# A change to a kernel

A Trainium2 kernel in Tile for eight cores. Each change is traced through the code before it is run; then its result is given, and at the end why.

## The reference

~~~python
import numpy as np
import jax
import jax.numpy as jnp
def _softmax(x, axis=-1):
    return jax.nn.softmax(x, axis=axis)
def _gelu(x):
    return jax.nn.gelu(x, approximate=True)
def _silu(x):
    return jax.nn.silu(x)
def _sigmoid(x):
    return jax.nn.sigmoid(x)
def _layernorm(x, axis=-1, eps=1e-05):
    m = jnp.mean(x, axis=axis, keepdims=True)
    v = jnp.var(x, axis=axis, keepdims=True)
    return (x - m) / jnp.sqrt(v + eps)
def _scatter_add(tgt, idx, src, axis=0):
    return tgt.at[idx].add(src)
def _segment_sum(src, seg, n):
    return jax.ops.segment_sum(src, seg, n)
kernel_name = 'mk_macaron_d1_jaxref_r8_1ba0fc'
def setup_float32(seed: int=0):
    np.random.seed(seed)
    _w = jnp.asarray
    def _L0_attn_setup():
        import jax, jax.numpy as jnp
        import numpy as np
        DIM = 128
        HEADS = 16
        DIM_HEAD = 64
        INNER = HEADS * DIM_HEAD
        EPS = 1e-10
        def safe_softmax(s):
            m = jnp.max(s, axis=-1, keepdims=True)
            e = jnp.exp(s - m)
            return e / (jnp.sum(e, axis=-1, keepdims=True) + EPS)
        key = jax.random.key(0)
        ks = jax.random.split(key, 6)
        B, N = (4, 256)
        x = jax.random.normal(ks[0], (B, N, DIM), dtype=jnp.float32)
        s_in = 1.0 / np.sqrt(DIM)
        s_inner = 1.0 / np.sqrt(INNER)
        Wq = jax.random.uniform(ks[1], (INNER, DIM), jnp.float32, -s_in, s_in)
        Wk = jax.random.uniform(ks[2], (INNER, DIM), jnp.float32, -s_in, s_in)
        Wv = jax.random.uniform(ks[3], (INNER, DIM), jnp.float32, -s_in, s_in)
        Wo = jax.random.uniform(ks[4], (DIM, INNER), jnp.float32, -s_inner, s_inner)
        bo = jax.random.uniform(ks[5], (DIM,), jnp.float32, -s_inner, s_inner)
        return {'x': x, 'Wq': Wq, 'Wk': Wk, 'Wv': Wv, 'Wo': Wo, 'bo': bo}
    _L0_attn_in = _L0_attn_setup()
    def _L0_ffn_setup():
        import jax, jax.numpy as jnp
        import numpy as np
        TOP_K = 8
        key = jax.random.key(0)
        k0, k1, k2, k3, k4 = jax.random.split(key, 5)
        B, S, D, E, F = (4, 256, 128, 64, 96)
        scale = 0.02
        return {'hidden_states': jax.random.normal(k0, (B, S, D), dtype=jnp.float32), 'gate_w': jax.random.normal(k1, (E, D), dtype=jnp.float32) * scale, 'gate_proj': jax.random.normal(k2, (E, D, F), dtype=jnp.float32) * scale, 'up_proj': jax.random.normal(k3, (E, D, F), dtype=jnp.float32) * scale, 'down_proj': jax.random.normal(k4, (E, F, D), dtype=jnp.float32) * scale}
    _L0_ffn_in = _L0_ffn_setup()
    _d = {'L0_attn_x': _L0_attn_in['x'], 'L0_attn_Wq': _L0_attn_in['Wq'], 'L0_attn_Wk': _L0_attn_in['Wk'], 'L0_attn_Wv': _L0_attn_in['Wv'], 'L0_attn_Wo': _L0_attn_in['Wo'], 'L0_attn_bo': _L0_attn_in['bo'], 'L0_ffn_gate_w': _L0_ffn_in['gate_w'], 'L0_ffn_gate_proj': _L0_ffn_in['gate_proj'], 'L0_ffn_up_proj': _L0_ffn_in['up_proj'], 'L0_ffn_down_proj': _L0_ffn_in['down_proj']}
    _x0 = _d['L0_attn_x']
    _d['L0_attn_x'] = jax.random.normal(jax.random.fold_in(jax.random.key(0), 1), (16, 256, 128), dtype=_x0.dtype)
    del _x0
    return _d
def reference_float32(L0_attn_x, L0_attn_Wq, L0_attn_Wk, L0_attn_Wv, L0_attn_Wo, L0_attn_bo, L0_ffn_gate_w, L0_ffn_gate_proj, L0_ffn_up_proj, L0_ffn_down_proj):
    def _L0_attn_ref(x, Wq, Wk, Wv, Wo, bo):
        import jax, jax.numpy as jnp
        import numpy as np
        DIM = 128
        HEADS = 16
        DIM_HEAD = 64
        INNER = HEADS * DIM_HEAD
        EPS = 1e-10
        def safe_softmax(s):
            m = jnp.max(s, axis=-1, keepdims=True)
            e = jnp.exp(s - m)
            return e / (jnp.sum(e, axis=-1, keepdims=True) + EPS)
        B, N, _ = x.shape
        scale = DIM_HEAD ** (-0.5)
        def split_heads(t):
            return t.reshape(B, N, HEADS, DIM_HEAD).transpose(0, 2, 1, 3)
        q = split_heads(x @ Wq.T)
        k = split_heads(x @ Wk.T)
        v = split_heads(x @ Wv.T)
        sim = jnp.einsum('bhid,bhjd->bhij', q, k) * scale
        attn = safe_softmax(sim)
        out = jnp.einsum('bhij,bhjd->bhid', attn, v)
        out = out.transpose(0, 2, 1, 3).reshape(B, N, INNER)
        return out @ Wo.T + bo
    def _L0_ffn_ref(hidden_states, gate_w, gate_proj, up_proj, down_proj):
        import jax, jax.numpy as jnp
        import numpy as np
        TOP_K = 8
        B, S, D = hidden_states.shape
        E = gate_w.shape[0]
        x = hidden_states.reshape(-1, D)
        T = x.shape[0]
        logits = x @ gate_w.T
        probs = jax.nn.softmax(logits, axis=-1)
        top_w, top_i = jax.lax.top_k(probs, TOP_K)
        top_w = top_w / jnp.sum(top_w, axis=-1, keepdims=True)
        cw = jnp.zeros((T, E), dtype=x.dtype).at[jnp.arange(T)[:, None], top_i].add(top_w)
        def step(acc, params):
            wg, wu, wd, w_e = params
            h = jax.nn.silu(x @ wg) * (x @ wu)
            return (acc + h @ wd * w_e[:, None], None)
        acc0 = jnp.zeros_like(x)
        out, _ = jax.lax.scan(step, acc0, (gate_proj, up_proj, down_proj, cw.T))
        return out.reshape(B, S, D)
    x = L0_attn_x
    x = x + 0.5 * _L0_ffn_ref(_layernorm(x, axis=-1), L0_ffn_gate_w, L0_ffn_gate_proj, L0_ffn_up_proj, L0_ffn_down_proj)
    x = x + _L0_attn_ref(_layernorm(x, axis=-1), L0_attn_Wq, L0_attn_Wk, L0_attn_Wv, L0_attn_Wo, L0_attn_bo)
    x = x + 0.5 * _L0_ffn_ref(_layernorm(x, axis=-1), L0_ffn_gate_w, L0_ffn_gate_proj, L0_ffn_up_proj, L0_ffn_down_proj)
    return x
_drawn_inputs = setup_float32
def setup_float32(seed=0):
    import zlib
    import numpy as np
    out = dict(_drawn_inputs(seed))
    spreads = {}
    factors = {'L0_attn_Wq': 4.633,
     'L0_attn_Wk': 4.598,
     'L0_attn_bo': 2.804,
     'L0_ffn_gate_w': 8.0,
     'L0_ffn_gate_proj': 8.0,
     'L0_ffn_up_proj': 8.0,
     'L0_ffn_down_proj': 8.0}
    for name, (base, spread) in spreads.items():
        noise = np.random.default_rng([zlib.crc32(name.encode()), seed]).standard_normal(out[name].shape)
        drawn = base * np.exp(spread * noise) if base else spread * noise
        out[name] = jnp.asarray(drawn.astype(out[name].dtype))
    for name, factor in factors.items():
        out[name] = (out[name] * factor).astype(out[name].dtype)
    return out
def setup_inputs():
    return {k: jnp.asarray(v).astype(jnp.bfloat16) for k, v in setup_float32(0).items()}
def reference(**inputs):
    out = reference_float32(**{k: v.astype(jnp.float32) for k, v in inputs.items()})
    return jax.tree.map(lambda v: v.astype(jnp.bfloat16), out)
~~~

## The kernel

This version passes the check below.

~~~python
from concourse import mybir
import concourse.bass as bass
from concourse.masks import make_identity
ACT = mybir.ActivationFunctionType
ALU = mybir.AluOpType
AX = mybir.AxisListType
ET = mybir.EngineType
BF = mybir.dt.bfloat16
F32 = mybir.dt.float32
PSUM = bass.MemoryType.PSUM
NCORES = 8
E, F, D = 64, 96, 128
NJ, NC3 = 16, 3
LN_EPS = 1e-5
SM_EPS = 1e-10
def input_shard_spec():
    return {"L0_attn_x": (("core_a", "core_b", "hbm"), None, None)}
def kernel(tc, ins, outs):
    nc = tc.nc
    out = outs[0][:, :, :]
    ins = {k: v[tuple(slice(None) for _ in v.shape)] for k, v in ins.items()}
    x_in = ins["L0_attn_x"]
    wg_in = ins["L0_ffn_gate_proj"]
    wu_in = ins["L0_ffn_up_proj"]
    wd_in = ins["L0_ffn_down_proj"]
    with (
        tc.sbuf_pool(name="const", bufs=1) as cp,
        tc.sbuf_pool(name="work", bufs=2) as wp,
        tc.tile_pool(name="psA", bufs=6, space=PSUM) as psA,
        tc.tile_pool(name="psY", bufs=2, space=PSUM) as psY,
        tc.manual_schedule(),
    ):
        def spdma(out, in_):
            return nc.sync.dma_start(out=out, in_=in_)
        xb = cp.tile([128, 2, 2, D], BF, name="xb")
        for b in range(2):
            spdma(xb[:, b], x_in[b].rearrange("(p c) d -> p c d", c=2))
        gwn = cp.tile([E, D], BF, name="gwn")
        spdma(gwn[:], ins["L0_ffn_gate_w"][:, :])
        wg = cp.tile([128, E * F], BF, name="wg")
        wu = cp.tile([128, E * F], BF, name="wu")
        wd = cp.tile([128, NJ, NC3 * D], BF, name="wd")
        wd_v = wd_in.rearrange("e f d -> (e f d)").rearrange("(j p q) -> p j q", p=128, q=NC3 * D)
        def load_gu(e0, e1):
            for w, src in ((wg, wg_in), (wu, wu_in)):
                spdma(w[:, e0 * F:e1 * F].rearrange("p (e f) -> p e f", f=F),
                      src[e0:e1].rearrange("e d f -> d e f"))
        def load_d(j0, j1):
            spdma(wd[:, j0:j1], wd_v[:, j0:j1])
        load_gu(0, 4)
        load_gu(4, 12)
        load_gu(12, 24)
        load_gu(24, 32)
        load_d(0, 8)
        warm = cp.tile([128, 1], F32, name="warm")
        nc.vector.memset(warm[:], 0.0)
        nc.scalar.activation(warm[:], warm[:], ACT.Silu)
        id32 = cp.tile([128, 128], F32, name="id32")
        make_identity(nc, id32[:])
        idb = cp.tile([128, 128], BF, name="idb")
        nc.scalar.copy(idb[:], id32[:])
        mhalf = cp.tile([128, 1], F32, name="mhalf")
        nc.vector.memset(mhalf[:], -0.5)
        ones1 = cp.tile([1, 128], BF, name="ones1")
        nc.vector.memset(ones1[:], 1.0)
        vt = [cp.tile([128, 2, 16, 65], BF, name=f"v{b}") for b in range(2)]
        for b in range(2):
            nc.gpsimd.memset(vt[b][:, :, :, 64:65], 1.0)
        gwT = cp.tile([128, E], F32, name="gwT")
        def flat(ap):
            return ap.rearrange("p a t -> p (a t)")
        def layernorm(x, xh, C):
            st = wp.tile([128, C, 6], F32, name=f"st{C}")
            mv = wp.tile([128, C, 2], F32, name=f"mv{C}")
            for c in range(C):
                nc.vector.bn_stats(st[:, c], x[:, c])
            for c in range(C):
                nc.vector.bn_aggr(mv[:, c], st[:, c])
            yield
            rs = wp.tile([128, C], F32, name=f"rs{C}")
            nc.vector.tensor_scalar(rs[:], mv[:, :, 1], LN_EPS, None, ALU.add)
            for k in range(0, C, 2):
                nc.gpsimd.tensor_tensor(out=rs[:, k:k + 2], in0=rs[:, k:k + 2], in1=mhalf[:].to_broadcast([128, 2]),
                                        op=ALU.pow)
            yield
            for c in range(C):
                nc.vector.tensor_scalar(xh[:, c], x[:, c], mv[:, c, 0:1], rs[:, c:c + 1], ALU.subtract, ALU.mult)
        def route_x(x, xT, C, box):
            xh = wp.tile([128, C, D], F32, name=f"xh{C}")
            yield from layernorm(x, xh, C)
            yield
            xT32 = wp.tile([128, C, 128], F32, name=f"xT32{C}")
            for k in range(0, C, 2):
                pt = psA.tile([128, 2, 128], F32, name="pt", tag="a")
                for c in range(2):
                    nc.tensor.transpose(pt[:, c], xh[:, k + c], id32[:])
                nc.scalar.copy(xT[:, 128 * k:128 * k + 256], flat(pt[:]))
                nc.vector.tensor_copy(xT32[:, k:k + 2], pt[:])
            box.append(xT32)
        def route_w(xT32, C, tagn, wb_aps, exp=False):
            pl = psA.tile([128, C, E], F32, name="pl", tag="a")
            for c in range(C):
                nc.tensor.matmul(pl[:, c], lhsT=xT32[:, c], rhs=gwT[:], start=True, stop=True)
            lg = wp.tile([128, C, E], F32, name=f"lg{C}")
            nc.vector.tensor_copy(lg[:], pl[:])
            m8 = wp.tile([128, C, 8], F32, name=f"m8{C}")
            lr = wp.tile([128, C, E], F32, name=f"lr{C}")
            nm = wp.tile([128, C], F32, name=f"nm{C}")
            th = wp.tile([128, C, E], F32, name=f"th{C}")
            ee = wp.tile([128, C, E], F32, name=f"ee{C}")
            yield
            for c in range(C):
                nc.vector.max(m8[:, c], lg[:, c])
            nc.vector.tensor_scalar(nm[:], m8[:, :, 0], -1.0 if exp else -0.5, None, ALU.mult)
            for c in range(C):
                nc.scalar.activation(th[:, c], lg[:, c], ACT.Exp if exp else ACT.Tanh, bias=nm[:, c:c + 1],
                                     scale=1.0 if exp else 0.5)
                nc.vector.match_replace(lr[:, c], m8[:, c], lg[:, c], -3.0e38)
            nc.vector.tensor_tensor(out=lr[:], in0=lr[:], in1=lg[:], op=ALU.not_equal)
            yield
            if exp:
                nc.vector.tensor_tensor(out=ee[:], in0=th[:], in1=lr[:], op=ALU.mult)
            else:
                nc.vector.tensor_scalar(lg[:], th[:], -1.0, 1.0, ALU.mult, ALU.add)
                nc.vector.scalar_tensor_tensor(ee[:], th[:], 1.0, lr[:], ALU.add, ALU.mult)
                for k in range(0, C, 2):
                    nc.vector.reciprocal(lg[:, k:k + 2], lg[:, k:k + 2])
                    yield
                nc.vector.tensor_tensor(out=ee[:], in0=ee[:], in1=lg[:], op=ALU.mult)
            sm = wp.tile([128, C], F32, name=f"sm{C}")
            nc.vector.tensor_reduce(out=sm[:], in_=ee[:], axis=AX.X, op=ALU.add)
            nc.vector.reciprocal(sm[:], sm[:])
            cw = wp.tile([128, C, E], BF, name=f"cw{C}")
            for c in range(C):
                nc.vector.tensor_scalar(cw[:, c], ee[:, c], sm[:, c:c + 1], 0.5, ALU.mult, ALU.mult)
            yield
            pc = psA.tile([E, C, 128], BF, name="pc", tag="a")
            for c in range(C):
                nc.tensor.transpose(pc[:, c], cw[:, c], idb[:])
            cwT = wp.tile([E, C * 128], BF, name=f"cwT{C}")
            nc.vector.tensor_copy(cwT[:], flat(pc[:]))
            dr = nc.dram_tensor(f"cw_{tagn}", [E, C * 128], BF)
            spdma(dr[:, :], cwT[:])
            for k, wb in enumerate(wb_aps):
                for i in range(4):
                    spdma(wb[32 * i:32 * i + 32],
                          dr[i::4, 256 * k:256 * k + 256].unsqueeze(0).to_broadcast([32, NJ, 256]))
        wgv = wg[:].rearrange("p (j i c) -> p j c i", c=NC3, i=128)
        wuv = wu[:].rearrange("p (j i c) -> p j c i", c=NC3, i=128)
        def ffn(units, xT, wb, y, hsched, dve_units, done):
            N = len(units)
            dsched, pool_t = {}, 0.0
            for n in sorted(hsched):
                for v in hsched[n]:
                    pool_t = max(pool_t, n + 0.3)
                    if v not in dve_units:
                        pool_t += 0.7 * (2 if v % 4 == 0 else 1)
                    dsched.setdefault(int(pool_t) + 1, []).append(v)
            sus, hs = {}, {}
            last = max(max(dsched), N - 1)
            for n in range(last + 1):
                downs = []
                for v in dsched.get(n, []):
                    j, b = units[v]
                    for i in range(2):
                        jj, bb = (j, i) if b is None else (2 * j + i, b)
                        for c3 in range(NC3):
                            for t in range(2):
                                downs.append((v, i, jj, bb, c3, t))
                if n < N:
                    sus[n] = wp.tile([128, 6, 256], BF, name="su", bufs=9)
                for m in range(3):
                    if n < N:
                        j, b = units[n]
                        g = psA.tile([128, 512], F32, name="g", tag="a")
                        u = psA.tile([128, 512], F32, name="u", tag="a")
                        for w, p in ((wgv, g), (wuv, u)):
                            if b is None:
                                nc.tensor.matmul(p[:], lhsT=w[:, j, m], rhs=xT[:], start=True, stop=True)
                            else:
                                for k in range(2):
                                    q = 2 * m + k
                                    nc.tensor.matmul(p[:, 256 * k:256 * k + 256], lhsT=w[:, 2 * j + q // 3, q % 3],
                                                     rhs=xT[:, 256 * b:256 * b + 256], start=True, stop=True)
                        s = wp.tile([128, 512], BF, name="s", bufs=4)
                        nc.scalar.activation(s[:], g[:], ACT.Silu)
                        so = flat(sus[n][:, 2 * m:2 * m + 2])
                        if m == 2:
                            ub = wp.tile([128, 512], BF, name="ub", bufs=3)
                            nc.scalar.copy(ub[:], u[:])
                            nc.vector.tensor_mul(so, s[:], ub[:])
                        else:
                            nc.vector.tensor_mul(so, s[:], u[:])
                    if m == 0:
                        for v in hsched.get(n, []):
                            j, b = units[v]
                            for i in range(2):
                                jj, bb = (j, i) if b is None else (2 * j + i, b)
                                sv = sus[v][:, i::2] if b is None else sus[v][:, 3 * i:3 * i + 3]
                                h = wp.tile([128, 3, 256], BF, name="h", bufs=10)
                                pool = (i == 0 or v % 4 == 0) and v not in dve_units
                                (nc.gpsimd if pool else nc.vector).tensor_mul(
                                    h[:], sv, wb[:, bb, jj].unsqueeze(1).to_broadcast([128, 3, 256]))
                                hs[v, i] = h
                            del sus[v]
                    k = (len(downs) * m) // 3
                    for v, i, jj, bb, c3, t in downs[(len(downs) * m) // 3:(len(downs) * (m + 1)) // 3]:
                        nc.tensor.matmul(
                            y[bb][:, t], lhsT=hs[v, i][:, c3, 128 * t:128 * t + 128],
                            rhs=wd[:, jj, c3 * D:c3 * D + D],
                            start=(jj == 0 and c3 == 0 and t == 0),
                            stop=(jj == NJ - 1 and c3 == NC3 - 1), skip_group_check=True)
                        if jj == NJ - 1 and c3 == NC3 - 1 and t == 1:
                            done(bb)
                    yield
        wnat, wT = {}, {}
        def load_attn_weights():
            for n in ("q", "k", "v"):
                wnat[n] = cp.tile([128, 8, D], BF, name=f"wn{n}")
                spdma(wnat[n][:], ins[f"L0_attn_W{n}"].rearrange("(a p) d -> p a d", p=128))
            wnat["o"] = cp.tile([128, 8, D], BF, name="wno")
            spdma(wnat["o"][:], ins["L0_attn_Wo"].rearrange("p (a d) -> p a d", d=D))
            bo2 = cp.tile([1, 2, D], BF, name="bo2")
            for c in range(2):
                spdma(bo2[:, c], ins["L0_attn_bo"].unsqueeze(0))
            return bo2
        def prep_attn_weights():
            for n in ("q", "k", "v", "o"):
                wT[n] = cp.tile([128, 8, D], BF, name=f"wT{n}")
                for hf in range(2):
                    p = psA.tile([128, 4, D], BF, name="pw", tag="a")
                    for a in range(4):
                        nc.tensor.transpose(p[:, a], wnat[n][:, 4 * hf + a], idb[:])
                    if n == "q":
                        nc.scalar.mul(wT[n][:, 4 * hf:4 * hf + 4], p[:], 0.125)
                    else:
                        nc.scalar.copy(wT[n][:, 4 * hf:4 * hf + 4], p[:])
                    yield
        rl = cp.tile([128, 2, 8, 2, 2], F32, name="rl")
        class Attn:
            def __init__(self, b):
                self.b = b
                self.qk, self.pe, self.o, self.oT = {}, {}, {}, {}
            def pre(self, x):
                b = self.b
                xh = wp.tile([128, 2, D], BF, name="xhb")
                yield from layernorm(x, xh, 2)
                yield
                pt = psA.tile([128, 2, 128], BF, name="pta", tag="a")
                for c in range(2):
                    nc.tensor.transpose(pt[:, c], xh[:, c], idb[:])
                self.xT = wp.tile([128, 256], BF, name="xTa")
                nc.vector.tensor_copy(self.xT[:], flat(pt[:]))
                yield
                for hp in range(2):
                    self.proj(hp)
                    yield
                for c in range(2):
                    for hf in range(2):
                        self.vproj(c, hf)
                        yield
                self.bias()
                for hp in range(2, 8):
                    self.proj(hp)
                    yield
            def vproj(self, c, hf):
                pv = psA.tile([128, 8, 64], F32, name="pv", tag="a")
                nc.tensor.matmul(flat(pv[:]), lhsT=self.xT[:, 128 * c:128 * c + 128],
                                 rhs=flat(wT["v"][:, 4 * hf:4 * hf + 4]), start=True, stop=True)
                nc.scalar.copy(vt[self.b][:, c, 8 * hf:8 * hf + 8, 0:64], pv[:])
            def bias(self):
                self.po = psY.tile([128, 2, D], F32, name="po", tag="y")
                nc.tensor.matmul(flat(self.po[:]), lhsT=ones1[:], rhs=flat(bo2[:]),
                                 start=True, stop=False, skip_group_check=True)
            def proj(self, hp):
                pqk = psA.tile([128, 2, 256], F32, name="pqk", tag="a")
                nc.tensor.matmul(pqk[:, 0], lhsT=wT["q"][:, hp], rhs=self.xT[:], start=True, stop=True)
                nc.tensor.matmul(pqk[:, 1], lhsT=wT["k"][:, hp], rhs=self.xT[:], start=True, stop=True)
                qk = wp.tile([128, 2, 256], BF, name="qk", bufs=16)
                nc.vector.tensor_copy(qk[:], pqk[:])
                self.qk[hp] = qk
            def scores(self, hp):
                qk = self.qk.pop(hp)
                ss = [psA.tile([128, 2, 256], F32, name=f"s{h}", tag="a") for h in "ab"]
                for kc in range(2):
                    for hh, s in enumerate(ss):
                        r = slice(64 * hh, 64 * hh + 64)
                        nc.tensor.matmul(s[:, kc], lhsT=qk[r, 1, 128 * kc:128 * kc + 128], rhs=qk[r, 0],
                                         start=True, stop=True)
                pe = wp.tile([128, 2, 2, 256], BF, name="pe", bufs=4)
                for hh, s in enumerate(ss):
                    nc.scalar.activation(pe[:, hh], s[:], ACT.Exp)
                self.pe[hp] = pe
            def av(self, hp):
                pe = self.pe.pop(hp)
                pav = psA.tile([128, 2, 2, 65], F32, name="pav", tag="a")
                for hh in range(2):
                    for qc in range(2):
                        for kc in range(2):
                            nc.tensor.matmul(pav[:, qc, hh], lhsT=pe[:, hh, kc, 128 * qc:128 * qc + 128],
                                             rhs=vt[self.b][:, kc, 2 * hp + hh], start=(kc == 0), stop=(kc == 1))
                r = rl[:, self.b, hp].unsqueeze(3)
                nc.vector.tensor_scalar(r, pav[:, :, :, 64:65], SM_EPS, None, ALU.add)
                nc.vector.reciprocal(r, r)
                o = wp.tile([128, 2, 2, 64], BF, name="o", bufs=4)
                nc.vector.tensor_mul(o[:], pav[:, :, :, 0:64], r.to_broadcast([128, 2, 2, 64]))
                self.o[hp] = o
            def outt(self, hp):
                o = self.o.pop(hp)
                pot = psA.tile([128, 2, 128], BF, name="pot", tag="a")
                for qc in range(2):
                    nc.tensor.transpose(pot[:, qc], o[:, qc].rearrange("p h d -> p (h d)"), idb[:])
                oT = wp.tile([128, 2, 128], BF, name="oT", bufs=4)
                nc.scalar.copy(oT[:], pot[:])
                self.oT[hp] = oT
            def outp(self, hp):
                oT = self.oT.pop(hp)
                for qc in range(2):
                    nc.tensor.matmul(self.po[:, qc], lhsT=oT[:, qc], rhs=wT["o"][:, hp],
                                     start=False, stop=(hp == 7), skip_group_check=True)
        x1 = cp.tile([128, 2, 2, D], F32, name="x1")
        x2 = cp.tile([128, 2, 2, D], F32, name="x2")
        x3 = cp.tile([128, 2, 2, D], BF, name="x3")
        every = cp.tile([128, 8, 2 * 2 * D], BF, name="every")
        xTs = [cp.tile([128, 512], BF, name=f"xT{i}") for i in range(2)]
        wbs = [cp.tile([128, 2, NJ, 256], BF, name="wb")] * 2
        jobs = []
        def drive(main, starts={}):
            for k, _ in enumerate(main):
                for f in starts.get(k, []):
                    jobs.append(f())
                for g in list(jobs):
                    if next(g, jobs) is jobs:
                        jobs.remove(g)
        box = []
        for _ in route_x(xb[:].rearrange("p b c d -> p (b c) d"), xTs[0], 4, box):
            pass
        def start():
            pg = psA.tile([128, E], BF, name="pg", tag="a")
            nc.tensor.transpose(pg[:], gwn[:], idb[:E, :E])
            nc.vector.tensor_copy(gwT[:], pg[:])
            yield from route_w(box[0], 4, "a", [wbs[0][:, b] for b in range(2)])
        def loads():
            load_gu(32, 44)
            load_gu(44, 56)
            load_d(8, 16)
            load_gu(56, 64)
            return
            yield
        bo2 = None
        def aloads():
            nonlocal bo2
            bo2 = load_attn_weights()
            yield
        att = [Attn(b) for b in range(2)]
        def done1(b):
            nc.vector.tensor_add(x1[:, b], y1[b][:], xb[:, b])
            jobs.append(att[b].pre(x1[:, b]))
        y1 = [psY.tile([128, 2, D], F32, name="y", tag="y") for _ in range(2)]
        units1 = [(j, None) for j in range(6)] + [(j, 0) for j in range(3, 8)] + [(j, 1) for j in range(3, 8)]
        hs1 = {6: [0], 7: [1, 2], 8: [3, 4], 9: [5, 6], 10: [7, 8], 11: [9, 10], 12: [11], 13: [12], 14: [13], 15: [14],
               16: [15]}
        drive(ffn(units1, xTs[0], wbs[0], y1, hs1, (2, 6, 10, 14, 15), done1),
              {0: [start], 7: [loads], 9: [aloads], 30: [prep_attn_weights]})
        def route2(b):
            nc.vector.tensor_add(x2[:, b], att[b].po[:], x1[:, b])
            bx = []
            yield from route_x(x2[:, b], xTs[1][:, 256 * b:256 * b + 256], 2, bx)
            yield
            yield from route_w(bx[0], 2, f"b{b}", [wbs[1][:, b]], exp=(b == 0))
        seq = [(b, hp) for b in range(2) for hp in range(8)]
        def astep(i):
            if i < len(seq):
                att[seq[i][0]].scores(seq[i][1])
            if 1 <= i <= len(seq):
                att[seq[i - 1][0]].av(seq[i - 1][1])
            if 3 <= i < len(seq) + 3:
                att[seq[i - 3][0]].outt(seq[i - 3][1])
            if i >= 4:
                att[seq[i - 4][0]].outp(seq[i - 4][1])
                if seq[i - 4][1] == 7:
                    jobs.append(route2(seq[i - 4][0]))
        def amain():
            for i in range(len(seq)):
                astep(i)
                yield
        def atail():
            for i in range(len(seq), len(seq) + 4):
                astep(i)
                yield
        drive(amain())
        def done2(b):
            nc.vector.tensor_add(x3[:, b], y2[b][:], x2[:, b])
        y2 = [psY.tile([128, 2, D], F32, name="y", tag="y") for _ in range(2)]
        units2 = [(j, b) for b in range(2) for j in range(8)]
        hs2 = {n + 1: [n] for n in range(16)}
        jobs.append(atail())
        drive(ffn(units2, xTs[1], wbs[1], y2, hs2, (14, 15), done2))
        x3f = x3[:].rearrange("p b c d -> p (b c d)")
        with tc.collective(replica_groups=[list(range(8))], shared_outs=[every[:]], sems=1) as cc:
            (recv,) = cc.sems
            cc.remote_dma_broadcast_einops(every[:], x3f, remote_sem=recv, repeat="R p f -> S p R f")
            cc.wait_inc(recv, 16, acquire=[every[:]])
        ov = out.rearrange("(r b) (p c) d -> b p r c d", b=2, c=2)
        ev = every[:].rearrange("p r (b c d) -> b p r c d", b=2, c=2)
        for b in range(2):
            spdma(ov[b], ev[b])
~~~

## The check

Each version is built for the chip and then run in the instruction-level simulator with its race detector on. The run must end, and the outputs must be finite and agree with the reference within bounds. A version can fail by a data race, a semaphore race, a deadlock, NaN or inf, wrong values, a read of memory that it has not written, or a refusal by the build. The simulator fills memory that was never written with NaN and refuses most reads of bytes that still belong to an earlier tile. Tile gives a tile its slot at its first write; tiles of one tag take their slots in the order in which the code first writes them, while other ready work may be reordered; a deadlock over slots is found when the kernel is built.

## Change 1, to the kernel above

~~~diff
--- before.py
+++ after.py
@@ -1,3 +1,4 @@
+from itertools import zip_longest
 from concourse import mybir
 import concourse.bass as bass
 from concourse.masks import make_identity
@@ -67,6 +68,11 @@
         for b in range(2):
             nc.gpsimd.memset(vt[b][:, :, :, 64:65], 1.0)
         gwT = cp.tile([128, E], F32, name="gwT")
+        zz = cp.tile([128, 512], BF, name="zz")
+        nc.vector.memset(zz[:], 0.0)
+        for _ in range(11):
+            pz = psA.tile([128, 512], F32, name="pz", tag="a")
+            nc.tensor.matmul(pz[:], lhsT=zz[:, 0:128], rhs=zz[:], start=True, stop=True)
         def flat(ap):
             return ap.rearrange("p a t -> p (a t)")
         def layernorm(x, xh, C):
@@ -125,7 +131,7 @@
                 nc.vector.scalar_tensor_tensor(ee[:], th[:], 1.0, lr[:], ALU.add, ALU.mult)
                 for k in range(0, C, 2):
                     nc.vector.reciprocal(lg[:, k:k + 2], lg[:, k:k + 2])
-                    yield
+                yield
                 nc.vector.tensor_tensor(out=ee[:], in0=ee[:], in1=lg[:], op=ALU.mult)
             sm = wp.tile([128, C], F32, name=f"sm{C}")
             nc.vector.tensor_reduce(out=sm[:], in_=ee[:], axis=AX.X, op=ALU.add)
@@ -133,6 +139,7 @@
             cw = wp.tile([128, C, E], BF, name=f"cw{C}")
             for c in range(C):
                 nc.vector.tensor_scalar(cw[:, c], ee[:, c], sm[:, c:c + 1], 0.5, ALU.mult, ALU.mult)
+            yield
             yield
             pc = psA.tile([E, C, 128], BF, name="pc", tag="a")
             for c in range(C):
@@ -147,7 +154,7 @@
                           dr[i::4, 256 * k:256 * k + 256].unsqueeze(0).to_broadcast([32, NJ, 256]))
         wgv = wg[:].rearrange("p (j i c) -> p j c i", c=NC3, i=128)
         wuv = wu[:].rearrange("p (j i c) -> p j c i", c=NC3, i=128)
-        def ffn(units, xT, wb, y, hsched, dve_units, done):
+        def ffn(units, xT, wb, y, hsched, dve_units, done, early=False):
             N = len(units)
             dsched, pool_t = {}, 0.0
             for n in sorted(hsched):
@@ -185,10 +192,10 @@
                         s = wp.tile([128, 512], BF, name="s", bufs=4)
                         nc.scalar.activation(s[:], g[:], ACT.Silu)
                         so = flat(sus[n][:, 2 * m:2 * m + 2])
-                        if m == 2:
+                        if m == 2 or (early and n == 0):
                             ub = wp.tile([128, 512], BF, name="ub", bufs=3)
                             nc.scalar.copy(ub[:], u[:])
-                            nc.vector.tensor_mul(so, s[:], ub[:])
+                            (nc.gpsimd if early and n < 5 else nc.vector).tensor_mul(so, s[:], ub[:])
                         else:
                             nc.vector.tensor_mul(so, s[:], u[:])
                     if m == 0:
@@ -332,14 +339,16 @@
                 for g in list(jobs):
                     if next(g, jobs) is jobs:
                         jobs.remove(g)
-        box = []
-        for _ in route_x(xb[:].rearrange("p b c d -> p (b c) d"), xTs[0], 4, box):
+        rt = [[], []]
+        xr = [route_x(xb[:, b], xTs[0][:, 256 * b:256 * b + 256], 2, rt[b]) for b in range(2)]
+        for _ in zip_longest(*xr):
             pass
+        pg = psA.tile([128, E], BF, name="pg", tag="a")
+        nc.tensor.transpose(pg[:], gwn[:], idb[:E, :E])
+        nc.vector.tensor_copy(gwT[:], pg[:])
         def start():
-            pg = psA.tile([128, E], BF, name="pg", tag="a")
-            nc.tensor.transpose(pg[:], gwn[:], idb[:E, :E])
-            nc.vector.tensor_copy(gwT[:], pg[:])
-            yield from route_w(box[0], 4, "a", [wbs[0][:, b] for b in range(2)])
+            for b in range(2):
+                yield from route_w(rt[b][0], 2, f"a{b}", [wbs[0][:, b]])
         def loads():
             load_gu(32, 44)
             load_gu(44, 56)
@@ -360,8 +369,8 @@
         units1 = [(j, None) for j in range(6)] + [(j, 0) for j in range(3, 8)] + [(j, 1) for j in range(3, 8)]
         hs1 = {6: [0], 7: [1, 2], 8: [3, 4], 9: [5, 6], 10: [7, 8], 11: [9, 10], 12: [11], 13: [12], 14: [13], 15: [14],
                16: [15]}
-        drive(ffn(units1, xTs[0], wbs[0], y1, hs1, (2, 6, 10, 14, 15), done1),
-              {0: [start], 7: [loads], 9: [aloads], 30: [prep_attn_weights]})
+        drive(ffn(units1, xTs[0], wbs[0], y1, hs1, (2, 6, 10, 14, 15), done1, True),
+              {0: [start], 12: [loads], 14: [aloads], 30: [prep_attn_weights]})
         def route2(b):
             nc.vector.tensor_add(x2[:, b], att[b].po[:], x1[:, b])
             bx = []
~~~

### Trace

**Step 1. The diff, hunk by hunk.**
- Import of `zip_longest`.
- New `zz` (bf16, 1 KiB per partition), zeroed, and eleven `pz` matmuls on PSUM tag `a`.
- `route_w`: the `yield` after the reciprocals leaves the loop, so non-exp gives one yield there whatever `C` is.
- `route_w`: a second bare `yield` before `pc`, in both the exp and the tanh path.
- `ffn`: a new argument `early`; for `n == 0` each `u` goes through `ub`; for `n < 5` the `ub` product goes to `nc.gpsimd`.
- First routing: two `C=2` generators interleaved, each with its own `rt[b]`; `pg` and `gwT` are made before `ffn`.
- `start`: two `route_w` calls in sequence, DRAM names `cw_a0` and `cw_a1`.
- `drive`: `early=True`, `loads` from 7 to 12, `aloads` from 9 to 14.

**Step 2. Do the `pz` matmuls read or hold anything wrong?** `nc.vector.memset(zz[:], 0.0)` writes all 512 columns before the first matmul. Each output is 512 fp32, one 2 KiB bank. Tag `a` has six slots, and matmuls 7 to 11 reuse slots whose only accessor is an earlier matmul on the same engine. Nobody reads `pz`, and later tiles of the tag begin with `start=True` or a transpose. The banks are clean for them.

**Step 3. Is the early `gpsimd` product legal?** On `nc.gpsimd` the operands are `so`, `s` and `ub`, all in SBUF; `u` itself is read by `nc.scalar.copy(ub[:], u[:])`. The Trainium skill's PSUM page forbids GpSimd any PSUM operand, and none is given here. For `n == 0` three `ub` tiles are used, equal to `bufs=3`; the next at `n=1, m=2` waits for the first product, which depends on nothing later. For `1 <= n < 5` and `m < 2` the `else` branch keeps VectorE reading `u`. Legal.

**Step 4. Do the two interleaved `route_x` calls collide on tags?** With `C=2` each of `xh2`, `st2`, `mv2`, `rs2` and `xT322` is written once per `b`, two slots for two tiles. Each `xT322` tile must live until `route_w` has run its matmul for its own `b`; the next write of that tag is in `route2`, far later. `xTs[0]` gets columns 0:256 and 256:512. The pair `xb[:, b]` is [128, 2, D], matching `x[:, c]`. The old `C=4` tags vanish, so space falls by more than `zz` adds. `gwT` is written before `ffn` starts, hence before `pl` reads it. All bytes have a writer first.

**Step 5. Is `wb` ready for the first FFN?** In `drive`, the body of step `k` is traced, then each job advances once. `ffn` yields once per `m`, so `k = 3n + m`. `hs1` first has unit 0 at `n=6, m=0`, which is `k=18`.
`route_w` in tanh form with `C=2` yields after `ee`'s allocation, after `not_equal`, after the reciprocal, and twice before `pc`: five. Advance 6 finishes `b=0` and enters `b=1`; advance 11 finishes `b=1`, at `k=10`. Both halves of `wb` are written eight steps before `k=18`.

**Step 6. Are the later loads still ahead of use?** `loads` is advanced at `k=12`. Units 0 to 5 use experts 0 to 23; unit 6 is `(3, 0)`, experts 24 to 31, loaded in the preamble; unit 7 is `(4, 0)` at `k=21`, experts 32 to 39. That is after 12. `wd` for `jj >= 8` is first needed by unit 7 and later, whose down products come after `n=9`. `aloads` at 14 precedes `prep_attn_weights` at 30. Those moves hold.

**Step 7. The extra yield in `route_w` also delays `route2`. Does `wb` for the second FFN still come first?** `route2(0)` is appended in `astep(11)`, since `seq[7] = (0, 7)`. The body runs first and the job list is copied after it, so advance 1 falls at `i=11` and advance 5 at `i=15`, where `amain` ends.

Yields of `route2(0)`, with `exp=True`:
- 1 and 2 in `layernorm`, 3 in `route_x` after it;
- 4 in `route2` itself (by then `xTs[1]` columns 0:256 are written, at `i=14`);
- 5 after `ee`'s allocation, 6 after `not_equal`;
- 7 after `cw`, and 8, the new one;
- the ninth advance runs `pc`, the store to `dr`, and the loads into `wb`.

In the `drive` of the second FFN, advance 6 is at `k=0`, 7 at `k=1`, 8 at `k=2`, and 9 at `k=3`, after the body of `k=3`.

The body of `k=3` is `n=1, m=0`. `hs2 = {n + 1: [n] for n in range(16)}` gives `[0]`, and the code emits `tensor_mul(h[:], sv, wb[:, bb, jj]...)` for unit 0, `(j, b) = (0, 0)`, with `jj` 0 and 1. This read is traced before the new `wb` is written. Without the added yield the eighth advance wrote `wb` at `k=2`, one step ahead; there was no slack.

**Step 8. What does that read find?** `wbs = [cp.tile([128, 2, NJ, 256], BF, name="wb")] * 2` is one tile under two names. The bytes at `wb[:, 0, 0]` and `wb[:, 0, 1]` therefore hold the routing weights of the first FFN, written in step 5. They are written, finite and of the same tile, so neither NaN nor a foreign-tile refusal arises. Since Tile derives dependencies from the traced order, the read depends on the old loads, and the new DMAs into `wb` wait for the read as a write after read. No race, and no cycle, because those DMAs are not needed by the products ahead of them.

So experts 0 to 7 (`dr[i::4]` puts expert `4*jj + i` in partition group `i`) are weighted for all 256 tokens of batch 0 by the routing of `x` instead of `x2`. Unit 1 is multiplied at `k=6`, after the write, and is right.

**Step 9. Does batch 1 suffer too?** `atail` reaches `astep(19)` at `k=3`; `route2(1)` first advances at `k=4`. In tanh form it yields nine times and finishes at advance 10, `k=13`. Its columns of `xTs[1]` are first read at `n=8`, `k=24`. Batch 1 is safe.

**Step 10. Is the error large enough?** The gate weights are scaled by 8, giving logits with a spread near 1.8, and `x2` differs from `x` by an FFN and an attention term of sizeable magnitude. Top-8 membership and weights change for many tokens. One eighth of the experts is mis-weighted in half of the output, an error of perhaps several per cent of the output's size, well above bf16 rounding. The bounds are not printed, which leaves a small doubt.

**Step 11. Weighing.** The only fault found is the stale read of `wb` in step 7. It is fixed by trace order, so it occurs on every schedule. The forecast is a run that ends cleanly with finite but wrong values for the first sequence of each core.

Verdict before the run: it gives wrong values (chance of passing: 6 in 100).

### Result

The version gave wrong values.

~~~text
AssertionError: relative error 1.161459e-01 > 2e-2
assert 0.11614591084107834 < 0.02
~~~

## Trying a fix

Step 7 found it: the second `yield` before `pc` moves the `wb` loads of `route2(0)` from k=2 to k=3, behind unit 0's read. The stale weights give the relative error 1.161459e-01 against 2e-2. The exp form, used only there, must lose that `yield`; the tanh form keeps it.

~~~diff
--- before.py
+++ after.py
@@ -140,5 +140,6 @@
             for c in range(C):
                 nc.vector.tensor_scalar(cw[:, c], ee[:, c], sm[:, c:c + 1], 0.5, ALU.mult, ALU.mult)
-            yield
+            if not exp:
+                yield
             yield
             pc = psA.tile([E, C, 128], BF, name="pc", tag="a")
~~~

With `exp=True` seven yields remain, so the eighth advance of `route2(0)` traces the `wb` loads at k=2, before the read in the body of k=3. The tanh calls keep their count: the first routing ends at k=10 against k=18, batch 1 at k=13 against its first product at k=27. No tile or byte is added. The remaining risk is a second value fault hidden by the first; the recount shows none. Chance of passing: 95 in 100.

The patched version passed the check.

The run confirms that tracing the `wb` loads one advance earlier in the exp form brings the values within the bound; the patched version was not run on a chip. The patch cures the fault and gives up the second `yield` for `route2(0)` alone. The margin is again one step. Moving unit 0 from key 1 to key 2 in `hs2` would trace its product three driver steps later, at k=6; that is another place to mend, and it was not tried. The change's other hunks passed together; none was tested alone.

## Why change 1 failed

Tile takes its dependencies from the traced order, so a read gets what was traced before it, and a write traced later waits for that read. Before the change only the count of steps put the loads ahead of the read: the yields of `route2(0)`, those in `route_w` among them, against the schedule in `hs2`, one step ahead, with no slack. A separate tile for the second FFN would not have mended the order; the read would then have found bytes never written. A chip would be harmed too, since the emitted program itself holds the wrong order.

The trace in hindsight. The forecast was right, and step 7 decided it; steps 5, 6 and 9 hold on a recount. Step 10 rested on a guess, as the bounds were not printed: "perhaps several per cent" proved low beside the reported error, though how that relative error is formed is not printed. The result settles its doubt that the error exceeds the bound. The trace named no second fault, and the run of the patched version showed none.

To carry over. When a yield is added to or removed from a generator that a driver advances one step per iteration, recount for every caller the step at which its last write is traced against the first read of that tile. Do this above all where a reused tile holds older valid values.
